# A change to a kernel

A Trainium2 kernel in raw Bass for eight cores. Each change is traced through the code before it is run; then its result is given, and at the end why.

## The inputs

From the reference program:

~~~python
kernel_name = 'mk_adaln_d1_jaxref_r4_1ace7e'
~~~

The reference program's inputs, by name, type and shape, before any split over the cores:

~~~text
L0_attn_hidden_states: float32 [4, 512, 1024]
L0_attn_in_proj_w: float32 [1024, 4096]
L0_attn_conv_w: float32 [2048, 4]
L0_attn_conv_b: float32 [2048]
L0_attn_x_proj_w: float32 [96, 2048]
L0_attn_dt_proj_w: float32 [2048, 64]
L0_attn_dt_bias: float32 [2048]
L0_attn_A_log: float32 [2048, 16]
L0_attn_D_param: float32 [2048]
L0_attn_out_proj_w: float32 [1024, 2048]
L0_attn_dt_ln_w: float32 [64]
L0_attn_B_ln_w: float32 [16]
L0_attn_C_ln_w: float32 [16]
L0_ffn_W_res: float32 [16, 1024]
L0_ffn_W_pre: float32 [4, 1024]
L0_ffn_W_post: float32 [4, 1024]
L0_ffn_H_res_base: float32 [4, 4]
L0_ffn_H_pre_base: float32 [4]
L0_ffn_H_post_base: float32 [4]
L0_ffn_gate: float32 [1]
L0_ffn_W_branch: float32 [256, 256]
L0_c: float32 [4, 1024]
L0_wmod: float32 [1024, 6144]
~~~

## The kernel

This version passes the check below. Parts that the changes do not touch are left out, as marked.

~~~python
from contextlib import ExitStack
import concourse.bass as bass
from concourse import mybir
F32, F32R = mybir.dt.float32, mybir.dt.float32r
ALU = mybir.AluOpType
ACT = mybir.ActivationFunctionType
AX = mybir.AxisListType.X
CORES = 8
P = 128
B, L, H = 4, 512, 1024
DIN, N, K, R = 2048, 16, 4, 64
TM = B * L // CORES
T = 2 * TM
M0 = T - TM
TT, MT = T // P, TM // P
KH, KD = H // P, DIN // P
E = R + 2 * N
S, C = 4, 256
NL = S * S + 2 * S
# ... lines 20 to 39 stand in the diff
OUT_STEP = 2
PASSES = ((0, 0), (0, 1), (1, 0))
ON_PE = 3
BALANCE_ASK = 7
class Steps:
    def __init__(self, eng, sem):
        self.eng, self.sem, self.n = eng, sem, 0
    def mark(self, ins):
        ins.then_inc(self.sem, 1)
        self.n += 1
# ... lines 50 to 78 stand in the diff
        with ExitStack() as first:
            def part(name, shape):
                return first.enter_context(nc.sbuf_tensor(name, shape, F32R))
            hT_parts = [part(f"hT_part{i}", [P, KH, T]) for i in range(2)]
            pairs = [part(f"w_parts{i}", [P, 2, H]) for i in range(HEAD - 1)]
            part("x_proj_place", [P, KD // 2, TM])
# ... lines 85 to 95 stand in the diff
        tmp = sb("tmp", [P, 6, T])
# ... lines 97 to 105 stand in the diff
        dtb = sb("dtb", [P, KD])
        alog = sb("alog", [P, KD, N])
        dsc = sb("dsc", [P, KD])
        dpw = sb("dpw", [R, DIN])
# ... lines 110 to 116 stand in the diff
        wlg = sb("wlg", [P, KH, NL])
# ... lines 118 to 135 stand in the diff
        modw = [dt_sb[:, 4 * r:4 * r + 4].rearrange("p (i a) t -> p i (a t)", i=2) for r in range(4)]
        c_bc, c_th, junk = (tmp[:, 2 * i:2 * i + 2].rearrange("p a t -> p (a t)") for i in range(3))
        signs = [tmp[:, 2 * i:2 * i + 2].rearrange("p a t -> p (a t)") for i in range(2)]
        cacc, cth = [tmp[:, i] for i in range(2)], [tmp[:, 2 + i] for i in range(2)]
        e_, e1_, l_ = ([tmp[:, 2 * k + i] for i in range(2)] for k in range(3))
# ... lines 141 to 150 stand in the diff
            return wring[:, i % WR]
# ... lines 152 to 156 left out
        h2 = dt_sb[:, 4:8].rearrange("p (q a) t -> p q (a t)", q=MT)
# ... lines 158 to 168 stand in the diff
        Pb, Eb = (xc_sb[:, 9, 64 + 16 * i:64 + 16 * i + MT * 2 * S] for i in range(2))
# ... lines 170 to 174 left out
        def slot_in(prefix, ring, i):
            return s[f"{prefix}{i % ring}"], 16 * (i // ring + 1)
        @block.sync
        def _(sp):
# ... lines 179 to 183 left out
            def load_mod_cols(k):
                if k >= 4:
                    sp.wait_ge(s["modc_done"], k - 3)
                sp.dma_start(modw[k % 4], w_mod_cols[k]).then_inc(s[f"modw_in{k % 4}"], 16)
            def used(i):
                if i < W_Z:
                    return s["w_split"], i - W_X + 1
# ... lines 191 to 198 stand in the diff
                    sp.wait_ge(*used(i - WR))
                if i < W_MOD:
                    src = w_in[i].rearrange("p k c -> p (k c)")
                elif i < W_OUT:
                    src = w_mod[(i - W_MOD) // QUARTERS, (i - W_MOD) % QUARTERS]
                else:
                    src = w_out[i - W_OUT]
                sem, _ = slot_in("w_in", WR, i)
# ... lines 207 to 215 stand in the diff
            load_mod_cols(1)
# ... lines 217 to 229 left out
            for dst, src in later:
# ... lines 231 to 238 stand in the diff
            loaded = W_Z + WR
# ... lines 240 to 250 stand in the diff
            sp.dma_start(out[0], x1[:, 0]).then_inc(s["out_st"], 16)
            sp.wait_ge(s["out_ready"], ON_PE)
            sp.dma_start(out[1], x1[:, 1]).then_inc(s["out_st"], 16)
            sp.wait_ge(s["out_st"], 16 * MT)
        @block.tensor
        def _(pe):
# ... lines 257 to 290 left out
            for kt in range(HEAD, KD):
# ... lines 292 to 295 left out
                else:
                    ssm(2 * (kt - HEAD))
# ... lines 298 to 327 stand in the diff
                    pe.wait_ge(s["sum_done"], MT * (N * (g + 1) - 1) + tt + 1)
# ... lines 329 to 364 stand in the diff
                        mm = pe.matmul(ps[2 * tt + half][:], z_sb[:, kt, tt * P:(tt + 1) * P],
                                       wslot(W_OUT + kt)[:, half * 512:(half + 1) * 512], start=(kt == 0), stop=(kt == KD - 1))
                        if kt == KD - 1:
                            mm.then_inc(s["out_mm"], 1)
                if MT - 1 in tiles and kt < KD - 1:
# ... lines 370 to 384 stand in the diff
            for tt in range(MT):
                for kt in range(KD - GK, KD):
                    project_out(kt, [tt])
            for tt in range(MT):
                pe.wait_ge(s["h2_done"], tt + 1)
                for j in range(2):
                    bank = 4 + j
# ... lines 392 to 423 left out
        def _(act):
            own = Steps(act, s["act_own"])
# ... lines 426 to 462 left out
            act.activation(ssq[0:E, :], ps[6][0:E, :], ACT.Square).then_inc(s["ssq_done"], 1)
            act.wait_ge(s["ms_done"], 1)
            own.link(act.activation(ssq[0:E, :], ps[7][0:E, :], ACT.Ln))
            act.activation(ssq[0:E, :], ssq[0:E, :], ACT.Exp, scale=-0.5).then_inc(s["rstd_rms"], 1)
# ... lines 467 to 522 stand in the diff
                own.link(act.activation(sm[:, 1, tt:tt + 1], sm[:, 0, tt:tt + 1], ACT.Ln))
                act.activation(sm[:, 1, tt:tt + 1], sm[:, 1, tt:tt + 1], ACT.Exp, scale=-0.5).then_inc(s["rstd2_ready"], 1)
# ... lines 525 to 527 left out
                act.activation(sq_out, h2[:, tt], ACT.Square, accum_out=Lall[:, tt, NL:NL + 1]).then_inc(s["ssq2_done"], 1)
# ... lines 529 to 565 left out
        def _(pool):
            def split_w(kt):
                pool.wait_ge(s["w_high"], kt + 1)
                pool.tensor_tensor(w_parts(kt)[:, 1], wslot(W_X + kt), w_parts(kt)[:, 0].bitcast(F32), ALU.subtract).then_inc(s["w_split"], 1)
# ... lines 570 to 573 left out
                pool.tensor_tensor(hT_parts[1][:, k, :], hT[:, k, :], hT_parts[0][:, k, :].bitcast(F32), ALU.subtract).then_inc(s["hT_split"], 1)
# ... lines 575 to 578 left out
                    split_w(HEAD)
# ... lines 580 to 596 stand in the diff
            for tt in range(MT):
# ... lines 598 to 602 left out
                pool.tensor_tensor(yp[:, tt], yp[:, tt], rows[:, 3], ALU.mult).then_inc(s["pool_own"], 1)
# ... lines 604 to 606 left out
        def _(dve):
            own = Steps(dve, s["dve_own"])
            def ts(out_, in_, a, b_, op0, op1=None):
                return dve.tensor_scalar(out_, in_, a, b_, op0, op1) if op1 is not None else dve.tensor_scalar(out_, in_, a, None, op0)
            def newton(r, v, t):
                own.link(dve.tensor_tensor(t, r, r, ALU.mult))
                own.link(dve.tensor_tensor(t, t, v, ALU.mult))
# ... lines 614 to 619 stand in the diff
            dve.scalar_tensor_tensor(ccol[:, 1], ccol[:, 1], 1.0, ccol[:, 0], ALU.add, ALU.mult).then_inc(s["silu_c"], 1)
            for tt in range(TT):
                dve.wait_ge(s[f"x_in{tt}"], 16)
                for half in range(2):
                    ins = dve.bn_stats(st[:, tt, half, :], x4[:, tt, 512 * half:512 * half + 512])
# ... lines 625 to 650 left out
                dve.tensor_copy(w_parts(kt)[:, 0], wslot(W_X + kt)).then_inc(s["w_high"], 1)
# ... lines 652 to 655 left out
                dve.tensor_copy(hT_parts[0][:, k, :], hT[:, k, :]).then_inc(s["hT_high"], 1)
# ... lines 657 to 666 left out
            dve.wait_ge(s["conv_in"], 16 * 4)
# ... lines 668 to 674 stand in the diff
            own.link(ts(gcol[:, 3:4], gcol[:, 2:3], -1.0, 1.0, ALU.mult, ALU.add))
# ... lines 676 to 695 left out
            def softplus(kt, part):
                i = kt % 2
                if part == 0:
                    dve.wait_ge(s["l_ready"], kt + 1)
                    own.mark(dve.scalar_tensor_tensor(e1_[i], e1_[i], 1.0, e_[i], ALU.subtract, ALU.subtract))
                elif part == 1:
                    dve.wait_ge(s["dve_own"], own.n)
                    own.mark(dve.tensor_tensor(l_[i], l_[i], e1_[i], ALU.subtract))
# ... lines 704 to 730 stand in the diff
                    ins = dve.scalar_tensor_tensor(ysum(g, tt), ps[4 + tt][:], c, ysum(g, tt), ALU.mult, ALU.add)
                ins.then_inc(s["sum_done"], 1)
            def silu_z(g):
                dve.wait_ge(s["tanh_z"], g + 1)
                dve.scalar_tensor_tensor(zgroup(g), zth[:], 1.0, zgroup(g), ALU.add, ALU.mult).then_inc(s["z_silu"], 1)
# ... lines 736 to 747 left out
            def floor_row(r, sign, part, done):
# ... lines 749 to 753 left out
                dve.wait_ge(s["dve_own"], own.n)
                if part == 1:
                    own.mark(dve.scalar_tensor_tensor(g, g, -1.0, g, ALU.mult, ALU.max))
                elif part == 2:
# ... lines 758 to 778 stand in the diff
                if step:
# ... lines 780 to 783 left out
                scan(GK * step + 3)
# ... lines 785 to 797 stand in the diff
                    floor_row(0, signs[0], n - FLOOR_STEP, "ga_ready")
# ... lines 799 to 913 left out
def kernel(**inputs):
# ... lines 915 to 918 left out
    att = {k[len("L0_attn_"):]: v for k, v in a.items() if k.startswith("L0_attn_")}
# ... lines 920 to 925 stand in the diff
    averages[E] = EPS_RMS
    w_mod = a["L0_wmod"]
    shared = {
# ... lines 929 to 932 left out
        "x_proj": cols(att["x_proj_w"].T, KD),
# ... lines 934 to 939 stand in the diff
        "averages": averages,
# ... lines 941 to 949 left out
    halves = L // TM
    maps = []
    for core in range(CORES):
        b, half = divmod(core, halves)
# ... lines 954 to 960 stand in the diff
        own = {k: np.ascontiguousarray(v) for k, v in own.items()}
# ... lines 962 to 965 left out
    build(nc, out=out, **args)
    r = run(nc, maps, core_ids=list(range(CORES)))
    return np.concatenate([r.results[core]["out_y"].reshape(TM, H) for core in range(CORES)]).reshape(B, L, H)
~~~

## The check

Each version is built for the chip and then run in the instruction-level simulator with its race detector on. The run must end, and the outputs must be finite and agree with the reference within bounds. A version can fail by a data race, a semaphore race, a deadlock, NaN or inf, wrong values, a read of memory that it has not written, or a refusal by the build. The simulator fills memory that was never written with NaN and refuses most reads of bytes that still belong to an earlier tile. The race detector takes semaphore waits and drains, with what follows from them, as order. Queue order serves between TensorE's matmuls and transposes, except in the row-tile case below; on another engine it does not order a compute instruction's write after an earlier compute instruction's read, whatever the distance. It also counts as data races, when nothing orders them, two engines on one PSUM bank and 32-partition quadrant, reads included; two matmuls from different row tiles of one tiling mode into one bank and quadrant; and two Pool instructions in which different Q7 cores both read or both write the same 16 partitions, the cores being counted from each operand's start partition. A wait on an engine's compute instruction covers its earlier compute instructions. Most reads of SBUF or PSUM bytes last written under another tensor's name are refused, padding included.

## Change 1, to the kernel above

~~~diff
--- before.py
+++ after.py
@@ -20,20 +20,24 @@
 ITERS, REFRESH, TAU = 50, 16, 0.1
 EPS_LN, EPS_RMS, EPS_FFN = 1e-5, 1e-6, 1.1920929e-07
 G_MIN = 0.25
-A_LEAST = 1e-24
-RESET = 1e28
+OFF_DIAGONAL = -1e4
 GK = 4
 NG = KD // GK
 STEPS = NG * N
-HR, VR, UR, BR, WR = 6, 4, 8, 4, 5
+QN = 4
+QUADS = NG * N // QN
+UNITS = 4 * QUADS
+KR = P // 2
+HR, VR, UR, BR, WR, ER, AR = 8, 2, 8, 4, 5, 2, 2
 HEAD = 4
 EXTRA = 2
 OTHER_MOD = 8
 QUARTERS = 4
 W_X, W_Z, W_MOD, W_OUT = 0, KD, 2 * KD, 2 * KD + OTHER_MOD * QUARTERS
 W_ALL = W_OUT + KD
-DT_GAP = 3
-DT_LAG = 2
+Z_FIRST = 4
+EARLY_UNITS = 6
+MOD_STEP = 31
 GATE_STEP = 1
 TANH_STEP, SILU_STEP = 12, 15
 FLOOR_STEP = 4
@@ -50,29 +54,54 @@
     def link(self, ins):
         self.mark(ins)
         self.eng.wait_ge(self.sem, self.n)
-def z_units(step):
-    g, n = divmod(step, N)
-    first = 4 if g == 0 else GATE_STEP + 1
-    return [g * KD // 2 + n - first] if g < 2 and first <= n < first + KD // 2 else []
-def mod_units(step):
-    g, n = divmod(step, N)
-    after_z = GATE_STEP + 1 + KD // 2
-    early = N - after_z
-    if g == 1 and n >= after_z:
-        return [n - after_z]
-    i = early + 2 * (n - GATE_STEP - 1)
-    return [i, i + 1] if g == 2 and early <= i < OTHER_MOD * QUARTERS else []
-def dt_units(step):
-    g, n = divmod(step, N)
-    return [GK * (g + 1) + n // DT_GAP] if g + 1 < NG and n % DT_GAP == 0 and n < DT_GAP * GK else []
+def units_by(step):
+    if step < -1:
+        return QN
+    return EARLY_UNITS if step < 0 else min(UNITS, 8 + 56 * step // 47)
+def prefix_units(step):
+    return range(units_by(step - 1), units_by(step))
+def unit_place(k):
+    quad, i = divmod(k, 4)
+    g, q = divmod(quad, N // QN)
+    pair, tt = divmod(i, 2)
+    return quad, g, q, pair, tt
+def full_quads(step):
+    return [k // 4 for k in prefix_units(step) if k % 4 == 3]
+def z_halves(step):
+    halves = []
+    for kt in range(Z_FIRST, KD):
+        first = 1 + 12 * (kt - Z_FIRST) // 5
+        if first <= step <= first + 1:
+            halves.append((kt, step - first))
+    return halves
+def dt_step(kt):
+    c = kt - GK
+    return 2 * c if c < GK else 3 * c - 3
+def dt_units(step, lag=0):
+    return [kt for kt in range(GK, KD) if dt_step(kt) + lag == step]
+def u_units(step):
+    units = []
+    for kt in range(GK, KD):
+        g = kt // GK
+        free = N * (g - 1) + 1 + kt % GK if g >= 2 else 0
+        if max(dt_step(kt) + 3, free) == step:
+            units.append(kt)
+    return units
+def part_units(step):
+    m, odd = divmod(step - MOD_STEP, 2)
+    return [m] if 0 <= m < OTHER_MOD and not odd else []
+def sum_units(step):
+    return part_units(step - 1)
 def out_units(step):
     g, n = divmod(step, N)
     return [n - OUT_STEP] if g == NG - 1 and OUT_STEP <= n < OUT_STEP + KD - GK else []
 def loads_used(step):
-    return W_Z + sum(len(z_units(i)) + len(mod_units(i)) + len(out_units(i)) for i in range(step))
-def build(nc, x, ident, carry, c_row, c_cols, w_in, conv_w, conv_b, x_proj, dt_proj, dt_bias, A_log, D_param,
+    z = sum(half for i in range(step) for _, half in z_halves(i))
+    mod = sum(len(part_units(i)) for i in range(step))
+    return W_Z + Z_FIRST + z + mod * QUARTERS + sum(len(out_units(i)) for i in range(step))
+def build(nc, x, ident, carry, c_row, c_cols, w_in, conv_w, conv_b, x_proj, dt_proj, dt_bias, A_log, A_diag, D_param,
           w_out, ln_w, averages, w_mod_cols, w_mod, W_logits, bases, gate, W_branch, out):
-    b_rows = nc.dram_tensor("b_rows", (N, T), F32).ap()
+    b_rows = nc.dram_tensor("b_rows", (N, TM), F32).ap()
     with ExitStack() as ctx:
         def sb(name, shape):
             return ctx.enter_context(nc.sbuf_tensor(name, shape, F32))
@@ -85,11 +114,13 @@
             pairs.append(part(f"w_parts{HEAD - 1}", [P, 2, H]))
             part("xc_place", [P, HEAD, T])
             pairs += [part(f"w_parts{HEAD + i}", [P, 2, H]) for i in range(EXTRA)]
-        u_sb = sb("u_sb", [P, UR, T])
-        vy = sb("vy", [P, VR + 2 * MT, T])
-        hring = sb("hring", [P, HR, T])
+        u_sb = sb("u_sb", [P, UR, TM])
+        hring = sb("hring", [P, HR, TM])
+        vy = sb("vy", [P, 2 * VR + 2 * MT, T])
         zth = sb("zth", [P, GK, TM])
-        bbc = sb("bbc", [P, BR, T])
+        bbc = sb("bbc", [P, BR, TM])
+        a_diag = sb("a_diag", [P, AR, GK * QN * KR])
+        ering = sb("ering", [P, ER, 2 * QN * P])
         z_sb = sb("z_sb", [P, KD, TM])
         xc_sb = sb("xc_sb", [P, KD, T])
         dt_sb = sb("dt_sb", [P, KD, T])
@@ -97,9 +128,14 @@
         wring = sb("wring", [P, WR, H])
         hT = sb("hT", [P, KH, T])
         idn = sb("idn", [P, P])
-        flags = sb("flags", [P, 2])
+        flags = sb("flags", [P, 1])
+        corner = sb("corner", [P, P])
+        ones = sb("ones", [P, 1])
+        u_pre = sb("u_pre", [P, 2, TM])
+        h0_rows = sb("h0_rows", [P, T])
+        h0 = sb("h0", [P, QUADS, QN, GK])
         ccol = sb("ccol", [P, 2, KH])
-        ccb = sb("ccb", [P, KH, P])
+        ccb = sb("ccb", [P, KH, 32])
         modc = sb("modc", [P, 2, KH])
         cw = sb("cw", [P, KD, K])
         cb = sb("cb", [P, KD])
@@ -110,7 +146,7 @@
         lnw = sb("lnw", [E, 1])
         avg = sb("avg", [E + 1, E])
         nrm = sb("nrm", [E + 1, T])
-        ccm = sb("ccm", [P, MT, 2 * N])
+        ccm = sb("ccm", [P, TT, 2 * N])
         st = sb("st", [P, TT, 2, 6])
         mv = sb("mv", [P, TT, 2])
         sm = sb("sm", [P, 3, TT])
@@ -118,18 +154,21 @@
         base = sb("base", [P, NL])
         gcol = sb("gcol", [P, 4])
         wbr = sb("wbr", [P, C // P, C])
-        ps = [ctx.enter_context(nc.psum_tensor(f"bank{i}", [P, T], F32)) for i in range(6)]
+        x_pair = ctx.enter_context(nc.psum_tensor("x_pair", [P, 2, T], F32))
+        ps = [x_pair[:, i] for i in range(2)]
+        ps += [ctx.enter_context(nc.psum_tensor(f"bank{i}", [P, T], F32)) for i in range(2, 6)]
         pair = ctx.enter_context(nc.psum_tensor("bank_pair", [P, 2, T], F32))
         ps += [pair[:, i] for i in range(2)]
         c_ps = pair[:].rearrange("p a t -> p (a t)")
         names = """early_in conv_in later_in x_in0 x_in1 x_in2 x_in3 modw_in0 modw_in1 modw_in2 modw_in3 w_in0 w_in1 w_in2
-            w_in3 w_in4 mod_part out_used tanh_c silu_c rates gate_exp var_ready rstd_ready xn_done xn_turned hT_done modc_done
+            w_in3 w_in4 out_used tanh_c silu_c rates gate_exp var_ready rstd_ready xn_done xn_turned hT_done modc_done
             tail_cut x_proj_done tap_done conv_done tanh_done xc_done ssm_done ssq_done ms_done rstd_rms nrm_done
-            b_st c_turned c_done dt_mm l_ready dt_done u_done dt_ready b_in0 b_in1 b_in2 b_in3 da_ready v_ready
+            b_st c_turned c_done dt_mm l_ready dt_done u_done b_in0 b_in1 b_in2 b_in3 da_ready v_ready
             scan_done h_turned sum_done z_mm z_ev mod_mm mod_ev conv_w_ready tanh_z z_silu y_turned gate_read gate_done out_mm
             xres_in ga_ready gb_ready var2_ready rstd2_ready h2_done ssq2_done h2_turned h2_ev logit_mm logit_ev ask answer
             pre_diag pre_turned pre_ev branch_mm y_scaled x1_done mix_diag mix_mm out_ready out_st ccb_done
-            act_own pool_own dve_own w_high w_split hT_high hT_split""".split()
+            act_own pool_own dve_own a_in0 a_in1 a_ready s_done upre_done u_turned ut_ready dt_read x_mm parts_ready sum_mm
+            e_ready w_ready c_mm c_ev h0_mm h0_ready corner_done w_high w_split hT_high hT_split""".split()
         s = {n: ctx.enter_context(nc.semaphore(n)) for n in names}
         x4 = vy[:].rearrange("p (q a) t -> p q (a t)", q=TT)
         xn = xc_sb[:, KD // 2:KD].rearrange("p (q a) t -> p q (a t)", q=TT)
@@ -141,10 +180,18 @@
         rows = hT[:].rearrange("p (r a) t -> p r (a t)", r=4)
         xpw = z_sb[:, 0:KD * E // TM].rearrange("p a t -> p (a t)").rearrange("p (k e) -> p k e", e=E)
         ssq = tmp[0:E + 1, 4]
-        def vslot(i):
-            return vy[:, i % VR]
+        def vslot(step):
+            return vy[:, 2 * (step % VR):2 * (step % VR) + 2].rearrange("p a (b t) -> p (a b) t", t=TM)
         def ysum(g, tt):
-            return vy[:, VR + (g % 2) * MT + tt]
+            return vy[:, 2 * VR + (g % 2) * MT + tt]
+        def suffix(kt):
+            return xc_sb[:, kt, 0:M0]
+        def u_turned(kt):
+            return dt_sb[:, kt, 0:M0]
+        def rates_of(quad):
+            return a_diag[:, quad % AR].rearrange("p (j n c) -> p j n c", j=GK, n=QN)
+        def weighted(k):
+            return ering[:, k % ER].rearrange("p (j n d) -> p j n d", j=2, n=QN)
         def zgroup(g):
             return z_sb[:, GK * g:GK * g + GK]
         def wslot(i):
@@ -158,11 +205,12 @@
         h2T = dt_sb[:, 8:12].rearrange("p a (b t) -> p (a b) t", t=TM)
         prod = dt_sb[:, 12:14]
         preT = dt_sb[:, 12].rearrange("p (q c) -> p q c", q=MT)
-        sq_out = hring[:, 0:2].rearrange("p a t -> p (a t)")
-        yp = hring[:, 2:6].rearrange("p (q a) t -> p q (a t)", q=MT)
+        sq_out = hring[:, 0:4].rearrange("p a t -> p (a t)")
+        yp = ering
+        mod_parts = tmp[:, 0]
         gated = [t.rearrange("p (i a) t -> p i (a t)", i=S) for t in (vy[:, 0:8], xc_sb[:, 0:8])]
         diag = tmp[:].rearrange("p a (b c) -> p (a b) c", c=P)
-        xres = u_sb[:, 0:4].rearrange("p (q a) t -> p q (a t)", q=MT)
+        xres = a_diag
         Tb = xc_sb[:, 8, 0:MT * S * S]
         Kb, Zb = (ps[6 + i][:, 0:MT * S * S] for i in range(2))
         Ub, Vb, Mb, Sb_, ub, vb, lnu, lnv = (xc_sb[:, 9, 8 * i:8 * i + MT * S] for i in range(8))
@@ -191,8 +239,7 @@
                 if i < W_MOD:
                     return s["z_mm"], i - W_Z + 1
                 if i < W_OUT:
-                    m, q = divmod(i - W_MOD, QUARTERS)
-                    return (s["mod_mm"], m + 1) if q == QUARTERS - 1 else (s["mod_part"], m * (QUARTERS - 1) + q + 1)
+                    return s["mod_mm"], (i - W_MOD) // QUARTERS + 1
                 return s["out_used"], i - W_OUT + 1
             def load_w(i):
                 if i >= WR:
@@ -207,9 +254,14 @@
                 sp.dma_start(wslot(i), src).then_inc(sem, 16)
             def load_b(step):
                 if step >= BR:
-                    sp.wait_ge(s["v_ready"], GK * (step - BR + 1))
+                    sp.wait_ge(s["v_ready"], step - BR + 1)
                 sem, _ = slot_in("b_in", BR, step)
                 sp.dma_start(bbc[:, step % BR], b_rows[step % N].partition_broadcast(P)).then_inc(sem, 16)
+            def load_rates(quad):
+                if quad >= AR:
+                    sp.wait_ge(s["e_ready"], 4 * (quad - AR + 1))
+                sem, _ = slot_in("a_in", AR, quad)
+                sp.dma_start(a_diag[:, quad % AR], A_diag[quad]).then_inc(sem, 16)
             load_mod_cols(0)
             load_w(0)
             load_w(1)
@@ -231,8 +283,11 @@
                 sp.dma_start(dst, src).then_inc(s["later_in"], 16)
             for i in range(HEAD + 1, W_Z + WR):
                 load_w(i)
+            sp.wait_ge(s["x_proj_done"], KD)
+            for quad in range(AR):
+                load_rates(quad)
             sp.wait_ge(s["nrm_done"], 1)
-            sp.dma_start(b_rows, nrm[R:R + N, :]).then_inc(s["b_st"], 16)
+            sp.dma_start(b_rows, nrm[R:R + N, M0:T]).then_inc(s["b_st"], 16)
             sp.wait_ge(s["b_st"], 16)
             for step in range(BR):
                 load_b(step)
@@ -240,11 +295,15 @@
             for step in range(STEPS):
                 if step and step + BR - 1 < STEPS:
                     load_b(step + BR - 1)
+                for quad in full_quads(step - 4):
+                    if quad + AR < QUADS:
+                        load_rates(quad + AR)
                 while loaded < min(W_ALL, loads_used(step) + WR):
                     load_w(loaded)
                     loaded += 1
-                if step == (NG - 1) * N + 1:
-                    sp.dma_start(xres, x[TT - MT:TT].rearrange("q p h -> p q h")).then_inc(s["xres_in"], 16)
+                if step == (NG - 1) * N + 4:
+                    sp.wait_ge(s["e_ready"], UNITS)
+                    sp.dma_start(xres[:], x[TT - MT:TT].rearrange("q p h -> p q h")).then_inc(s["xres_in"], 16)
             for i in range(loaded, W_ALL):
                 load_w(i)
             sp.wait_ge(s["out_ready"], 1)
@@ -298,30 +357,111 @@
                     ssm(2 * (kt - HEAD) + 1)
             for kt in range(KD - 2, KD):
                 ssm(kt)
+            DT_BANK = [0, 1, 4, 5]
+            in_pair = []
+            in_mid = []
+            def pair_free():
+                if in_pair:
+                    pe.wait_ge(*in_pair.pop())
+            def mid_free():
+                if in_mid:
+                    pe.wait_ge(*in_mid.pop())
+            def early_z(kt):
+                pe.wait_ge(*slot_in("w_in", WR, W_Z + kt))
+                if kt >= 2:
+                    pe.wait_ge(s["z_ev"], kt - 1)
+                for k in range(KH):
+                    mm = pe.matmul(ps[2 + kt % 2][:, 0:TM], wslot(W_Z + kt)[:, k * P:(k + 1) * P], hT[:, k, M0:T],
+                                   start=(k == 0), stop=(k == KH - 1))
+                mm.then_inc(s["z_mm"], 1)
+            def dt_product(kt):
+                if kt >= GK:
+                    pair_free()
+                bank = DT_BANK[kt] if kt < GK else 0
+                pe.matmul(ps[bank][:], dpw[:, kt * P:(kt + 1) * P], nrm[0:R, :], start=True, stop=True).then_inc(s["dt_mm"], 1)
+                if kt >= GK:
+                    in_pair.append((s["dt_read"], kt + 1))
+            def turn_u(kt, dst):
+                pe.wait_ge(s["upre_done"], kt + 1)
+                for tt in range(MT):
+                    mm = pe.transpose(dst[:, tt * P:(tt + 1) * P], u_pre[:, kt % 2, tt * P:(tt + 1) * P], idn[:])
+                mm.then_inc(s["u_turned"], 1)
+            def exponents(k):
+                quad, g, q, half, tt = unit_place(k)
+                if k % 4 == 0:
+                    pe.wait_ge(s["a_ready"], quad + 1)
+                pe.wait_ge(s["s_done"], GK * g + 2 * half + 2)
+                pair_free()
+                for j in range(2):
+                    kt = GK * g + 2 * half + j
+                    for r in range(2):
+                        rows_ = slice(r * KR, (r + 1) * KR)
+                        mm = pe.matmul(ps[r][:, j * TM:(j + 1) * TM], suffix(kt)[rows_, tt * P:(tt + 1) * P],
+                                       rates_of(quad)[rows_, 2 * half + j], start=True, stop=True)
+                mm.then_inc(s["x_mm"], 1)
+                in_pair.append((s["e_ready"], k + 1))
+            def contract(k):
+                quad, g, q, half, tt = unit_place(k)
+                pe.wait_ge(s["w_ready"], k + 1)
+                if k % 4 == 0 and quad:
+                    pe.wait_ge(s["c_ev"], quad)
+                for j in range(2):
+                    lo = 32 * (2 * half + j)
+                    mm = pe.matmul(ps[2][lo:lo + 32, :], ccm[:, tt, :], weighted(k)[:, j], start=(tt == 0), stop=(tt == 1))
+                mm.then_inc(s["c_mm"], 1)
+            def pick_h0(quad):
+                q = quad % (N // QN)
+                pe.wait_ge(s["c_ev"], quad + 1)
+                mid_free()
+                for i in range(QN):
+                    n = QN * q + i
+                    mm = pe.matmul(ps[3][:, TM + i * GK:TM + (i + 1) * GK], h0_rows[:, i * P:(i + 1) * P], idn[:, n::32],
+                                   start=True, stop=True)
+                mm.then_inc(s["h0_mm"], 1)
+                in_mid.append((s["h0_ready"], quad + 1))
+            early_z(0)
             pe.wait_ge(s["ssq_done"], 1)
             pe.matmul(ps[7][0:E, :], avg[:], ssq, start=True, stop=True).then_inc(s["ms_done"], 1)
+            early_z(1)
             pe.wait_ge(s["nrm_done"], 1)
-            def dt_product(kt):
-                if kt >= 2:
-                    pe.wait_ge(s["dt_done"], kt - 1)
-                pe.matmul(ps[kt % 2][:], dpw[:, kt * P:(kt + 1) * P], nrm[0:R, :], start=True, stop=True).then_inc(s["dt_mm"], 1)
-            dt_product(0)
-            for tt in range(MT):
-                mm = pe.transpose(ps[3][:, tt * 2 * N:(tt + 1) * 2 * N], nrm[R:E, M0 + tt * P:M0 + (tt + 1) * P], idn[R:E, R:E])
+            for kt in range(GK):
+                dt_product(kt)
+            for tt in range(TT):
+                mm = pe.transpose(ps[7][:, tt * 2 * N:(tt + 1) * 2 * N], nrm[R:E, tt * P:(tt + 1) * P], idn[R:E, R:E])
             mm.then_inc(s["c_turned"], 1)
-            for kt in range(1, GK):
-                dt_product(kt)
+            early_z(2)
+            for kt in range(2):
+                turn_u(kt, ps[6][:, kt * TM:(kt + 1) * TM])
+            pe.wait_ge(s["dt_read"], 2)
+            exponents(0)
+            early_z(3)
+            exponents(1)
+            pe.wait_ge(s["c_done"], 2)
+            for kt in range(2, GK):
+                turn_u(kt, ps[7][:, (kt - 2) * TM:(kt - 1) * TM])
+            exponents(2)
+            pe.wait_ge(s["z_ev"], Z_FIRST)
+            contract(0)
+            exponents(3)
+            contract(1)
+            exponents(4)
+            contract(2)
+            exponents(5)
+            contract(3)
+            pick_h0(0)
             def turn_h(step):
                 pe.wait_ge(s["scan_done"], GK * (step + 1))
                 for tt in range(MT):
                     if step:
                         pe.wait_ge(s["sum_done"], MT * (step - 1) + tt + 1)
                     g, n = divmod(step, N)
+                    if step == 0:
+                        pe.wait_ge(s["dt_read"], GK)
                     if n == 0 and g:
                         pe.wait_ge(s["gate_read"], GK * (MT * (g - 1) + tt + 1))
                     for j in range(GK):
                         mm = pe.transpose(ps[4 + tt][:, j * P:(j + 1) * P],
-                                          hring[:, (GK * step + j) % HR, M0 + tt * P:M0 + (tt + 1) * P], idn[:])
+                                          hring[:, (GK * step + j) % HR, tt * P:(tt + 1) * P], idn[:])
                     mm.then_inc(s["h_turned"], 1)
             def turn_y(g):
                 for tt in range(MT):
@@ -329,36 +469,41 @@
                     for j in range(GK):
                         mm = pe.transpose(ps[4 + tt][:, j * P:(j + 1) * P], ysum(g, tt)[:, j * P:(j + 1) * P], idn[:])
                     mm.then_inc(s["y_turned"], 1)
-            def project_z(kt):
-                pe.wait_ge(*slot_in("w_in", WR, W_Z + kt))
-                if kt >= 2:
-                    pe.wait_ge(s["z_ev"], kt - 1)
-                elif kt == 1:
-                    pe.wait_ge(s["c_done"], 1)
-                for k in range(KH):
-                    mm = pe.matmul(ps[2 + kt % 2][:, 0:TM], wslot(W_Z + kt)[:, k * P:(k + 1) * P], hT[:, k, M0:T],
+            def project_z(kt, half):
+                if half == 0:
+                    pe.wait_ge(*slot_in("w_in", WR, W_Z + kt))
+                mid_free()
+                for k in range(half * KH // 2, (half + 1) * KH // 2):
+                    mm = pe.matmul(ps[3][:, 0:TM], wslot(W_Z + kt)[:, k * P:(k + 1) * P], hT[:, k, M0:T],
                                    start=(k == 0), stop=(k == KH - 1))
-                mm.then_inc(s["z_mm"], 1)
-            def mod_rows(i):
-                m, q = divmod(i, QUARTERS)
-                if q == 0:
-                    if m == 0:
-                        pe.wait_ge(s["ccb_done"], 1)
-                    if m < 2:
-                        pe.wait_ge(s["z_ev"], KD)
-                    else:
-                        pe.wait_ge(s["mod_ev"], m - 1)
-                pe.wait_ge(*slot_in("w_in", WR, W_MOD + i))
+                if half == 1:
+                    mm.then_inc(s["z_mm"], 1)
+                    in_mid.append((s["z_ev"], kt + 1))
+            def mod_part(m):
+                if m == 0:
+                    pe.wait_ge(s["ccb_done"], 1)
+                for i in range(QUARTERS):
+                    pe.wait_ge(*slot_in("w_in", WR, W_MOD + QUARTERS * m + i))
+                pair_free()
                 for a in range(KH // QUARTERS):
-                    k = q * (KH // QUARTERS) + a
-                    mm = pe.matmul(ps[2 + m % 2][:], ccb[:, k, :], wslot(W_MOD + i)[:, a * 512:(a + 1) * 512], start=(k == 0), stop=(k == KH - 1))
-                mm.then_inc(s["mod_mm" if q == QUARTERS - 1 else "mod_part"], 1)
+                    for i in range(QUARTERS):
+                        k = i * (KH // QUARTERS) + a
+                        mm = pe.matmul(ps[0][32 * i:32 * i + 32, :], ccb[:, k, :], wslot(W_MOD + QUARTERS * m + i)[:, a * 512:(a + 1) * 512],
+                                       start=(a == 0), stop=(a == KH // QUARTERS - 1))
+                mm.then_inc(s["mod_mm"], 1)
+                in_pair.append((s["parts_ready"], m + 1))
+            def mod_sum(m):
+                if m == 0:
+                    pe.wait_ge(s["corner_done"], 4)
+                pair_free()
+                pe.matmul(ps[0][:], corner[:], mod_parts, start=True, stop=True).then_inc(s["sum_mm"], 1)
+                in_pair.append((s["mod_ev"], m + 1))
             def project_out(kt, tiles):
                 pe.wait_ge(*slot_in("w_in", WR, W_OUT + kt))
                 if kt == 0:
-                    pe.wait_ge(s["dt_done"], KD)
-                    pe.wait_ge(s["z_ev"], KD)
-                    pe.wait_ge(s["mod_ev"], OTHER_MOD)
+                    pe.wait_ge(s["h0_ready"], QUADS)
+                    pair_free()
+                    mid_free()
                 for tt in tiles:
                     pe.wait_ge(s["gate_done"], MT * (kt // GK) + tt + 1)
                     for half in range(2):
@@ -370,15 +515,31 @@
                     mm.then_inc(s["out_used"], 1)
             for step in range(STEPS):
                 g, n = divmod(step, N)
-                for kt in dt_units(step):
-                    dt_product(kt)
                 if g and n == 0:
                     turn_y(g - 1)
                 turn_h(step)
-                for kt in z_units(step):
-                    project_z(kt)
-                for i in mod_units(step):
-                    mod_rows(i)
+                units = prefix_units(step)
+                for k in units[:1]:
+                    exponents(k)
+                for k in prefix_units(step - 1):
+                    contract(k)
+                for quad in full_quads(step - 2):
+                    if quad:
+                        pick_h0(quad)
+                for kt, half in z_halves(step):
+                    project_z(kt, half)
+                for kt in dt_units(step):
+                    dt_product(kt)
+                for kt in dt_units(step, 3):
+                    pair_free()
+                    turn_u(kt, ps[0])
+                    in_pair.append((s["ut_ready"], kt + 1))
+                for m in part_units(step):
+                    mod_part(m)
+                for m in sum_units(step):
+                    mod_sum(m)
+                for k in units[1:]:
+                    exponents(k)
                 for kt in out_units(step):
                     project_out(kt, range(MT))
             turn_y(NG - 1)
@@ -467,56 +628,129 @@
             def log_part(kt):
                 i = kt % 2
                 act.wait_ge(s["dt_mm"], kt + 1)
+                src = ps[(0, 1, 4, 5)[kt] if kt < GK else 0]
                 if kt >= 2:
                     act.wait_ge(s["dt_done"], kt - 1)
-                own.link(act.activation(e_[i], ps[i][:], ACT.Abs, bias=dtb[:, kt:kt + 1]))
+                own.mark(act.activation(e_[i], src[:], ACT.Abs, bias=dtb[:, kt:kt + 1]))
+                act.activation(dt_sb[:, kt], src[:], ACT.Relu, bias=dtb[:, kt:kt + 1]).then_inc(s["dt_read"], 1)
+                act.wait_ge(s["act_own"], own.n)
                 own.link(act.activation(e_[i], e_[i], ACT.Exp, scale=-1.0))
                 own.link(act.activation(e1_[i], e_[i], ACT.Identity, bias=1.0))
-                act.activation(dt_sb[:, kt], ps[i][:], ACT.Relu, bias=dtb[:, kt:kt + 1])
                 act.activation(l_[i], e1_[i], ACT.Ln).then_inc(s["l_ready"], 1)
             def copy_z(kt):
                 act.wait_ge(s["z_mm"], kt + 1)
-                act.activation(z_sb[:, kt], ps[2 + kt % 2][:, 0:TM], ACT.Copy).then_inc(s["z_ev"], 1)
-            def copy_mod(m):
+                bank = 2 + kt % 2 if kt < Z_FIRST else 3
+                act.activation(z_sb[:, kt], ps[bank][:, 0:TM], ACT.Copy).then_inc(s["z_ev"], 1)
+            def exp_rates(quad):
+                act.wait_ge(*slot_in("a_in", AR, quad))
+                act.activation(a_diag[:, quad % AR], a_diag[:, quad % AR], ACT.Exp).then_inc(s["a_ready"], 1)
+            def copy_turned(kt, src):
+                act.wait_ge(s["u_turned"], kt + 1)
+                act.activation(u_turned(kt), src, ACT.Copy).then_inc(s["ut_ready"], 1)
+            def exponentials(k):
+                act.wait_ge(s["x_mm"], k + 1)
+                if k >= ER:
+                    act.wait_ge(s["c_mm"], k - ER + 1)
+                act.activation(ering[:, k % ER].rearrange("p (c r j) -> p r c j", r=2, j=KR),
+                               x_pair[:].rearrange("p r (c j) -> p r c j", j=KR), ACT.Exp, scale=-1.0).then_inc(s["e_ready"], 1)
+            def take_rows(quad):
+                act.wait_ge(s["c_mm"], 4 * quad + 4)
+                if quad:
+                    act.wait_ge(s["h0_mm"], quad)
+                act.activation(h0_rows[:], ps[2][:], ACT.Copy).then_inc(s["c_ev"], 1)
+            def take_h0(quad):
+                act.wait_ge(s["h0_mm"], quad + 1)
+                act.activation(h0[:, quad], ps[3][:, TM:TM + QN * GK].rearrange("p (n j) -> p n j", n=QN), ACT.Copy).then_inc(s["h0_ready"], 1)
+            def take_parts(m):
                 act.wait_ge(s["mod_mm"], m + 1)
                 if m == 0:
+                    act.wait_ge(s["dt_done"], KD - 1)
+                act.activation(mod_parts, ps[0][:], ACT.Copy).then_inc(s["parts_ready"], 1)
+            def copy_mod(m):
+                act.wait_ge(s["sum_mm"], m + 1)
+                if m == 0:
                     act.wait_ge(s["z_mm"], KD)
-                act.activation(rows[:, m // 2, (m % 2) * 512:(m % 2 + 1) * 512], ps[2 + m % 2][:], ACT.Identity,
+                act.activation(rows[:, m // 2, (m % 2) * 512:(m % 2 + 1) * 512], ps[0][:], ACT.Identity,
                                bias=1.0 if m // 2 == 2 else 0.0, scale=0.5).then_inc(s["mod_ev"], 1)
-            def decay(step, j):
+            def decay(step, half):
                 g, n = divmod(step, N)
-                i, kt = GK * step + j, GK * g + j
-                if n == 0:
-                    act.wait_ge(s["dt_ready"], kt + 1)
-                if i >= 2:
-                    act.wait_ge(s["scan_done"], i - 1)
-                act.activation(ps[6 + i % 2][:], dt_sb[:, kt, :], ACT.Exp, scale=alog[:, kt, n:n + 1]).then_inc(s["da_ready"], 1)
+                if step:
+                    act.wait_ge(s["scan_done"], GK * (step - 1) + 2 * half + 2)
+                for j in range(2):
+                    kt = GK * g + 2 * half + j
+                    if n == 0:
+                        act.wait_ge(s["dt_done"], kt + 1)
+                    ins = act.activation(ps[6 + half][:, j * TM:(j + 1) * TM], dt_sb[:, kt, M0:T], ACT.Exp, scale=alog[:, kt, n:n + 1])
+                ins.then_inc(s["da_ready"], 1)
             def tanh_of_z(g):
                 act.preload_act_table_set("exp_and_others")
                 if g:
                     act.wait_ge(s["gate_done"], MT * g)
                 act.activation(zth[:], zgroup(g), ACT.Tanh, scale=0.5).then_inc(s["tanh_z"], 1)
+                if g < 2:
+                    act.preload_act_table_set("natural_log_exp_and_others")
+            for quad in range(AR):
+                exp_rates(quad)
+            copy_z(0)
             log_part(0)
+            copy_z(1)
             act.wait_ge(s["c_turned"], 1)
-            act.activation(ccm[:], ps[3][:, 0:MT * 2 * N].rearrange("p (q c) -> p q c", q=MT), ACT.Copy).then_inc(s["c_done"], 1)
+            act.activation(ccm[:, 0:MT], ps[7][:, 0:MT * 2 * N].rearrange("p (q c) -> p q c", q=MT), ACT.Copy, scale=flags[:, 0:1]
+                           ).then_inc(s["c_done"], 1)
+            act.activation(ccm[:, MT:TT], ps[7][:, MT * 2 * N:TT * 2 * N].rearrange("p (q c) -> p q c", q=MT), ACT.Copy
+                           ).then_inc(s["c_done"], 1)
             log_part(1)
-            for step in range(STEPS):
+            log_part(2)
+            copy_z(2)
+            for kt in range(2):
+                copy_turned(kt, ps[6][:, kt * TM:(kt + 1) * TM])
+            exponentials(0)
+            log_part(3)
+            copy_z(3)
+            exponentials(1)
+            for kt in range(2, GK):
+                copy_turned(kt, ps[7][:, (kt - 2) * TM:(kt - 1) * TM])
+            exponentials(2)
+            exponentials(3)
+            decay(0, 0)
+            decay(0, 1)
+            exponentials(4)
+            take_rows(0)
+            take_h0(0)
+            exponentials(5)
+            for step in range(1, STEPS + 2):
                 g, n = divmod(step, N)
-                for j in range(GK):
-                    decay(step, j)
-                    if step == 0 and j + 2 < GK:
-                        log_part(j + 2)
-                    if n == TANH_STEP and j == 0:
+                if step < STEPS:
+                    decay(step, 0)
+                units = prefix_units(step - 2) if step > 1 else ()
+                for k in units[:1]:
+                    exponentials(k)
+                if step < STEPS:
+                    decay(step, 1)
+                    if n == TANH_STEP:
                         tanh_of_z(g)
-                for kt in dt_units(step - 1):
-                    if kt % GK == 0 and g:
-                        act.preload_act_table_set("natural_log_exp_and_others")
+                for kt in dt_units(step - 2):
                     log_part(kt)
-                for kt in z_units(step - 2):
-                    copy_z(kt)
-                for i in mod_units(step - 2):
-                    if i % QUARTERS == QUARTERS - 1:
-                        copy_mod(i // QUARTERS)
+                for kt in dt_units(step - 2, 3):
+                    copy_turned(kt, ps[0][:, 0:M0])
+                for m in part_units(step - 2):
+                    take_parts(m)
+                for m in sum_units(step - 2):
+                    copy_mod(m)
+                for k in units[1:]:
+                    exponentials(k)
+                for quad in full_quads(step - 3):
+                    if quad:
+                        take_rows(quad)
+                for quad in full_quads(step - 4):
+                    if quad:
+                        take_h0(quad)
+                for kt, half in z_halves(step - 2):
+                    if half:
+                        copy_z(kt)
+                for k in prefix_units(step - 1):
+                    if k % 4 == 0 and k // 4 >= AR:
+                        exp_rates(k // 4)
             act.preload_act_table_set("natural_log_exp_and_others")
             for tt in range(MT):
                 act.wait_ge(s["var2_ready"], tt + 1)
@@ -580,17 +814,32 @@
             for kt in range(HEAD + 1, KD):
                 split_w(kt)
             pool.wait_ge(s["silu_c"], 2)
-            pool.tensor_copy(ccb[:], ccol[:, 1].rearrange("p (k o) -> p k o", o=1).to_broadcast([P, KH, P])).then_inc(s["ccb_done"], 1)
-            for step in range(STEPS):
+            pool.tensor_copy(ccb[:], ccol[:, 1].rearrange("p (k o) -> p k o", o=1).to_broadcast([P, KH, 32])).then_inc(s["ccb_done"], 1)
+            def weigh(k):
+                quad, g, q, half, tt = unit_place(k)
+                lo = GK * g + 2 * half
+                pool.wait_ge(s["e_ready"], k + 1)
+                u = dt_sb[:, lo:lo + 2, tt * P:(tt + 1) * P].rearrange("p j (o d) -> p j o d", o=1).to_broadcast([P, 2, QN, P])
+                pool.tensor_tensor(weighted(k), weighted(k), u, ALU.mult).then_inc(s["w_ready"], 1)
+            def make_v(step):
                 g, n = divmod(step, N)
                 pool.wait_ge(*slot_in("b_in", BR, step))
-                for j in range(GK):
-                    i, kt = GK * step + j, GK * g + j
-                    if n == 0:
-                        pool.wait_ge(s["u_done"], kt + 1)
-                    if i >= VR:
-                        pool.wait_ge(s["scan_done"], i - VR + 1)
-                    pool.tensor_tensor(vslot(i), u_sb[:, kt % UR], bbc[:, step % BR], ALU.mult).then_inc(s["v_ready"], 1)
+                if n == 0:
+                    pool.wait_ge(s["u_done"], GK * (g + 1))
+                if step >= VR:
+                    pool.wait_ge(s["scan_done"], GK * (step - VR + 1))
+                lo = GK * g % UR
+                b = bbc[:, step % BR].rearrange("p (o t) -> p o t", o=1).to_broadcast([P, GK, TM])
+                pool.tensor_tensor(vslot(step), u_sb[:, lo:lo + GK], b, ALU.mult).then_inc(s["v_ready"], 1)
+            weigh(0)
+            weigh(1)
+            make_v(0)
+            weigh(2)
+            weigh(3)
+            for step in range(1, STEPS):
+                make_v(step)
+                for k in prefix_units(step - 2):
+                    weigh(k)
             pool.wait_ge(s["gb_ready"], 1)
             pool.wait_ge(s["h2_done"], MT)
             pool.wait_ge(s["ask"], BALANCE_ASK)
@@ -614,6 +863,11 @@
                 own.link(ts(t, t, -0.5, 1.5, ALU.mult, ALU.add))
                 own.link(dve.tensor_tensor(r, r, t, ALU.mult))
             dve.memset(nrm[E:E + 1, :], 1.0)
+            own.mark(dve.memset(ones[:], 1.0))
+            own.mark(dve.memset(corner[:], 0.0))
+            dve.wait_ge(s["dve_own"], own.n)
+            for i in range(4):
+                dve.memset(corner[32 * i:32 * i + 1, :], 1.0).then_inc(s["corner_done"], 1)
             dve.wait_ge(s["early_in"], 16 * 4)
             dve.wait_ge(s["tanh_c"], 2)
             dve.scalar_tensor_tensor(c_ps, c_th, 1.0, c_bc, ALU.add, ALU.mult).then_inc(s["silu_c"], 1)
@@ -668,7 +922,7 @@
             ts(cw[:], cw[:], 0.5, None, ALU.mult).then_inc(s["conv_w_ready"], 1)
             ts(cb[:], cb[:], 0.5, None, ALU.mult).then_inc(s["conv_w_ready"], 1)
             dve.wait_ge(s["rates"], 1)
-            own.mark(ts(alog[:], alog[:], A_LEAST, -1.0, ALU.max, ALU.mult))
+            own.mark(ts(alog[:], alog[:], -1.0, None, ALU.mult))
             dve.wait_ge(s["gate_exp"], 1)
             own.link(ts(gcol[:, 1:2], gcol[:, 1:2], 1.0, None, ALU.add))
             own.link(dve.reciprocal(gcol[:, 2:3], gcol[:, 1:2]))
@@ -704,27 +958,40 @@
                 else:
                     dve.wait_ge(s["dve_own"], own.n)
                     dve.tensor_tensor(dt_sb[:, kt], dt_sb[:, kt], l_[i], ALU.add).then_inc(s["dt_done"], 1)
+            def suffix_sums(kt):
+                dve.wait_ge(s["dt_done"], kt + 1)
+                if kt >= 2:
+                    dve.wait_ge(s["u_turned"], kt - 1)
+                own.mark(dve.tensor_tensor(u_pre[:, kt % 2], dt_sb[:, kt, 0:M0], xc_sb[:, kt, 0:M0], ALU.mult))
+                dve.wait_ge(s["dve_own"], own.n)
+                own.mark(dve.memset(xc_sb[:, kt, M0 - 1:M0], 0.0))
+                dve.tensor_tensor_scan(xc_sb[:, kt, M0 - 2::-1], ones[:, 0:1].to_broadcast([P, M0 - 1]), dt_sb[:, kt, M0 - 1:0:-1], 0.0, ALU.mult, ALU.add
+                                       ).then_inc(s["s_done"], 1)
             def make_u(kt):
                 dve.wait_ge(s["dt_done"], kt + 1)
                 if kt >= UR:
-                    dve.wait_ge(s["v_ready"], GK * N * (kt // GK - 1))
-                dve.tensor_tensor(u_sb[:, kt % UR], dt_sb[:, kt], xc_sb[:, kt], ALU.mult).then_inc(s["u_done"], 1)
-            def reset_state(kt):
-                dve.wait_ge(s["u_done"], kt + 1)
-                ts(dt_sb[:, kt, M0:M0 + 1], dt_sb[:, kt, M0:M0 + 1], flags[:, 1:2], None, ALU.add).then_inc(s["dt_ready"], 1)
+                    dve.wait_ge(s["v_ready"], N * (kt // GK - 1))
+                dve.tensor_tensor(u_sb[:, kt % UR], dt_sb[:, kt, M0:T], xc_sb[:, kt, M0:T], ALU.mult).then_inc(s["u_done"], 1)
             def scan(i):
-                step = i // GK
-                dve.wait_ge(s["v_ready"], i + 1)
-                dve.wait_ge(s["da_ready"], i + 1)
+                step, j = divmod(i, GK)
+                g, n = divmod(step, N)
+                if j == 0:
+                    dve.wait_ge(s["v_ready"], step + 1)
+                    if n % QN == 0:
+                        dve.wait_ge(s["h0_ready"], step // QN + 1)
+                if j % 2 == 0:
+                    dve.wait_ge(s["da_ready"], i // 2 + 1)
                 if i >= HR:
                     dve.wait_ge(s["h_turned"], MT * ((i - HR) // GK + 1))
-                dve.tensor_tensor_scan(hring[:, i % HR], ps[6 + i % 2][:], vslot(i), 0.0, ALU.mult, ALU.add).then_inc(s["scan_done"], 1)
+                bank, half = 6 + j // 2, j % 2
+                dve.tensor_tensor_scan(hring[:, i % HR], ps[bank][:, half * TM:(half + 1) * TM], vslot(step)[:, j], h0[:, step // QN, n % QN, j:j + 1],
+                                       ALU.mult, ALU.add).then_inc(s["scan_done"], 1)
             def add_state(step, tt):
                 g, n = divmod(step, N)
                 dve.wait_ge(s["h_turned"], MT * step + tt + 1)
                 if step == 0:
-                    dve.wait_ge(s["c_done"], 1)
-                c = ccm[:, tt, N + n:N + n + 1]
+                    dve.wait_ge(s["c_done"], 2)
+                c = ccm[:, MT + tt, N + n:N + n + 1]
                 if n == 0:
                     ins = ts(ysum(g, tt), ps[4 + tt][:], c, None, ALU.mult)
                 else:
@@ -758,21 +1025,15 @@
                     own.mark(ts(g, g, G_MIN, None, ALU.max))
                 else:
                     dve.scalar_tensor_tensor(g, sign, -1.0, g, ALU.add, ALU.mult).then_inc(s[done], 1)
-            def time_step(kt):
+            for kt in range(GK):
                 for part in range(3):
                     softplus(kt, part)
+                suffix_sums(kt)
                 make_u(kt)
-                reset_state(kt)
-            time_step(0)
-            time_step(1)
             for step in range(STEPS):
                 g, n = divmod(step, N)
                 scan(GK * step)
-                if step == 0:
-                    time_step(2)
                 scan(GK * step + 1)
-                if step == 0:
-                    time_step(3)
                 if g and n == GATE_STEP:
                     for tt in range(MT):
                         skip(g - 1, tt)
@@ -785,13 +1046,14 @@
                 if g and n == GATE_STEP + 1:
                     for tt in range(MT):
                         gate_sums(g - 1, tt)
-                for j in range(GK if g + 1 < NG else 0):
-                    kt, part = GK * (g + 1) + j, n - DT_GAP * j - DT_LAG
-                    if 0 <= part < 3:
-                        softplus(kt, part)
-                    if part == 3:
-                        make_u(kt)
-                        reset_state(kt)
+                for kt in dt_units(step, 2):
+                    softplus(kt, 0)
+                    softplus(kt, 1)
+                for kt in dt_units(step, 3):
+                    softplus(kt, 2)
+                    suffix_sums(kt)
+                for kt in u_units(step):
+                    make_u(kt)
                 if n == SILU_STEP:
                     silu_z(g)
                 if g == NG - 1 and FLOOR_STEP <= n < FLOOR_STEP + 4:
@@ -920,6 +1182,11 @@
     ffn = {k[len("L0_ffn_"):]: v for k, v in a.items() if k.startswith("L0_ffn_")}
     def cols(w, k):
         return w.reshape(k, P, *w.shape[1:]).swapaxes(0, 1)
+    def diagonal(w):
+        d = np.full((NG, N // QN, 2, KR, GK, QN, KR), OFF_DIAGONAL, np.float32)
+        for c in range(KR):
+            d[:, :, :, c, :, :, c] = w.reshape(NG, GK, 2, KR, N // QN, QN)[:, :, :, c].transpose(0, 3, 2, 1, 4)
+        return d.reshape(QUADS, P, GK * QN * KR)
     averages = np.zeros((E + 1, E), np.float32)
     for lo, hi in ((0, R), (R, R + N), (R + N, E)):
         averages[lo:hi, lo:hi] = 1.0 / (hi - lo)
@@ -934,6 +1201,7 @@
         "dt_proj": att["dt_proj_w"].T,
         "dt_bias": cols(att["dt_bias"], KD),
         "A_log": cols(att["A_log"], KD),
+        "A_diag": diagonal(att["A_log"]),
         "D_param": cols(att["D_param"], KD),
         "w_out": att["out_proj_w"].T.reshape(KD, P, H),
         "ln_w": np.concatenate([att["dt_ln_w"], att["B_ln_w"], att["C_ln_w"]]).reshape(E, 1),
@@ -954,7 +1222,7 @@
         tokens = att["hidden_states"][b].reshape(halves, TM, H)
         own = {
             "x": np.concatenate([tokens[0], tokens[half]]).reshape(TT, P, H),
-            "carry": np.tile(np.array([[1.0, 0.0] if half else [0.0, RESET]], np.float32), (P, 1)),
+            "carry": np.full((P, 1), 1.0 if half else 0.0, np.float32),
             "c_row": a["L0_c"][b],
             "c_cols": a["L0_c"][b].reshape(KH, P).T,
         }
~~~

### Trace

1. Hunks in order.
- Constants and helpers: VR becomes 2 and HR 8; adds ER, AR, QN and unit schedules (`units_by`, `z_halves`, `dt_step`).
- `build`: `A_diag` argument; `b_rows` is (N, TM).
- SBUF: u_sb, hring, bbc resized; a_diag, ering, corner, ones, u_pre, h0_rows, h0 added; ccb, ccm, flags resized.
- PSUM: banks 0 and 1 become `x_pair`.
- Semaphores: `mod_part`, `dt_ready` dropped; a_in*, a_ready, s_done, upre_done, u_turned, ut_ready, dt_read, x_mm, parts_ready, sum_mm, e_ready, w_ready, c_mm, c_ev, h0_mm, h0_ready, corner_done added.
- Views: vslot, suffix, u_turned, rates_of, weighted; yp on ering, xres on a_diag.
- SP: `load_rates`, whole-step `v_ready` counts, moved xres load.
- PE: early z, `turn_u`, `exponents`, `contract`, `pick_h0`, halved z, mod parts.
- ACT, Pool, DVE: the matching producers and consumers.
- Host: `diagonal`, `carry`.

2. Does the overlay of the `first` stack still line up? The parts before `x_proj_place` take 32 + 24 = 56 KiB. New tensors before z_sb: u_sb 8, hring 8, vy (2*2+4)*2 = 16, zth 4, bbc 4, a_diag 8, ering 8, in all 56 KiB. z_sb therefore stays on `x_proj_place`, and vy stays at 16 to 32 KiB.

3. Space in bytes. Large tensors: 56+16+32+32+12+20+16 = 184 KiB = 188416. Small ones: idn 512, flags 4, corner 512, ones 4, u_pre 2048, h0_rows 2048, h0 1024, ccol 64, ccb 1024, modc 64, cw 256, cb 64, dtb 64, alog 1024, dsc 64, dpw 8192, lnw 4, avg 384, nrm 2048, ccm 512, st 192, mv 32, sm 48, wlg 768, base 96, gcol 16, wbr 2048, in all 23116. The total is 211532 against about 208 KiB, which the Trainium skill's SBUF page gives as usable. It fits with about 1,300 bytes left; padding five small tensors to 32 bytes costs about 116. PSUM is 2+4+2 = 8 banks.

4. Operands. `exponents` takes 64 rows by 128 columns from `suffix(kt)` and [64, 4, 64] = 256 moving columns; r = 0 writes bank 0 and r = 1 bank 1, so the two row tiles never share a bank. The Pool product is [P, 2, 4, 128] on each side, three free dims, all in SBUF. `contract` writes 32-partition quadrants at lo = 0, 32, 64, 96. The scan output `xc_sb[:, kt, M0 - 2::-1]` has 255 elements, equal to `dt_sb[:, kt, M0 - 1:0:-1]`. These shapes match.

5. Follow the PE prologue. After `early_z(1)` it waits for `nrm_done`, runs `dt_product(0..3)` into banks 0, 1, 4, 5, transposes nrm into bank 7, runs `early_z(2)` and then `turn_u(0, ...)`. Its first line is `pe.wait_ge(s["upre_done"], kt + 1)`, so upre_done >= 1 for kt = 0.

6. Who increments `upre_done`? The producer of u_pre is DVE, in `suffix_sums`: `own.mark(dve.tensor_tensor(u_pre[:, kt % 2], ...))`. `mark` does `ins.then_inc(self.sem, 1)` with sem = `dve_own`. The next instruction is `own.mark(dve.memset(xc_sb[:, kt, M0 - 1:M0], 0.0))`, again `dve_own`. The scan ends in `.then_inc(s["s_done"], 1)`. None of the three raises `upre_done`.

7. Could another line raise it? Added lines containing `upre_done` are the names list and the wait in `turn_u`. The name is new, absent from the old names string, so no unchanged left-out line can use it as a key: the old build, which passes, had no such entry. Added increments elsewhere: corner_done, s_done, u_done, scan_done on DVE; w_ready, v_ready on Pool; dt_read, l_ready, ut_ready, a_ready, e_ready, c_ev, h0_ready, parts_ready, mod_ev, da_ready on ACT; x_mm, c_mm, h0_mm, u_turned, sum_mm, mod_mm on PE. `upre_done` stays 0.

8. What stops? PE stands at `turn_u(0)` for ever. ACT runs log_part(0), the ccm copies, log_part(1), log_part(2), copy_z(2), then `copy_turned(0, ...)` waits for `u_turned` >= 1, which only `turn_u` raises. ACT's log_part(2) needs dt_done >= 1, which DVE gives. DVE runs kt = 0 and 1, then needs l_ready 3, which log_part(2) supplies; `suffix_sums(2)` waits for `u_turned` >= 1 and stops. Pool's `weigh(0)` waits for `e_ready`, which needs x_mm from `exponents(0)`, after the stopped PE instruction. SP runs out of slots later. No engine can release PE.

9. Is a race certain before that point? a_diag is loaded after `x_proj_done` >= KD, and its bytes at 40 to 48 KiB held w_parts. Those are read by the x products, which precede x_proj in the dependency chain. dt banks 0, 1, 4, 5 are written after `nrm_done`. `early_z` writes banks 2 and 3 before `ssq_done`; their earlier users are in left-out lines, so nothing is concluded. Inside `suffix_sums` the product reads xc before the memset, and `dve.wait_ge(s["dve_own"], own.n)` orders them. The scan does not touch the memset's element. No race is shown by printed lines.

10. A later place: bank 3. z for kt = 4 runs half 0 at step 1 and half 1 at step 2. `prefix_units(0)` = 6, 7, so `full_quads(0)` = [1] and step 2 issues `pick_h0(1)` before `project_z(4, 1)`. Its matmuls have `start=True` on 128 partitions of `ps[3][:, TM + ...]`. The Trainium skill's PSUM page says such a matmul clears the written bits of the whole bank in the quadrants it writes, so the k = 4 matmul with start false overwrites the first half's sum. The units also fill quads at steps 4, 7, 14, 21 and 24, each inside an open z group, spoiling kt 6, 7, 10, 13 and 14. This would give wrong values, but only at loop steps that come after the prologue.

11. Ranking. The missing `upre_done` increment is met first, on every schedule, before the main loop starts; the bank 3 clearing lies behind it and is never reached. Forecast: the run hangs with PE waiting for `upre_done` >= 1, ACT and DVE waiting for `u_turned`, and Pool waiting for `e_ready`.

Verdict before the run: it deadlocks (chance of passing: 2 in 100).

### Result

The version deadlocked.

~~~text
DeadlockException: Deadlock detected!
simulate(): machine quiescent with 25 timeline(s) still parked — deadlock:
  core 0 I-139: parked on SemWait { wait: SyncWait { sync_type: semaphore, id: 154, ant_name: Some("z_mm"), wait_mode: sem_ge_imm, wait_value: Some(4), wait_reg: None }, receive_overhead_ns: 0 }
  core 0 I-3113: parked on SemWait { wait: SyncWait { sync_type: semaphore, id: 197, ant_name: Some("u_turned"), wait_mode: sem_ge_imm, wait_value: Some(1), wait_reg: None }, receive_overhead_ns: 8 }
  core 0 I-4186: parked on SemWait { wait: SyncWait { sync_type: semaphore, id: 203, ant_name: Some("e_ready"), wait_mode: sem_ge_imm, wait_value: Some(1), wait_reg: None }, receive_overhead_ns: 35 }
  core 0 I-4872: parked on SemWait { wait: SyncWait { sync_type: semaphore, id: 197, ant_name: Some("u_turned"), wait_mode: sem_ge_imm, wait_value: Some(1), wait_reg: None }, receive_overhead_ns: 7 }
[cut]
~~~

## Trying a fix

Steps 5 to 8 found it: PE's `upre_done` wait (cut) leaves ACT and DVE at `u_turned` 1, Pool at `e_ready` 1, SP at `z_mm` 4. Waiting for `s_done` covers product and scan, so `copy_turned` cannot overwrite what the scan reads. Step 10's bank 3 slip is mended too.

~~~diff
--- before.py
+++ after.py
@@ -57,5 +57,5 @@
 def units_by(step):
     if step < -1:
-        return QN
+        return QN if step == -2 else 0
     return EARLY_UNITS if step < 0 else min(UNITS, 8 + 56 * step // 47)
 def prefix_units(step):
@@ -71,5 +71,5 @@
     halves = []
     for kt in range(Z_FIRST, KD):
-        first = 1 + 12 * (kt - Z_FIRST) // 5
+        first = 1 + (12 * (kt - Z_FIRST) - 1) // 5
         if first <= step <= first + 1:
             halves.append((kt, step - first))
@@ -168,5 +168,5 @@
             xres_in ga_ready gb_ready var2_ready rstd2_ready h2_done ssq2_done h2_turned h2_ev logit_mm logit_ev ask answer
             pre_diag pre_turned pre_ev branch_mm y_scaled x1_done mix_diag mix_mm out_ready out_st ccb_done
-            act_own pool_own dve_own a_in0 a_in1 a_ready s_done upre_done u_turned ut_ready dt_read x_mm parts_ready sum_mm
+            act_own pool_own dve_own a_in0 a_in1 a_ready s_done u_turned ut_ready dt_read x_mm parts_ready sum_mm
             e_ready w_ready c_mm c_ev h0_mm h0_ready corner_done w_high w_split hT_high hT_split""".split()
         s = {n: ctx.enter_context(nc.semaphore(n)) for n in names}
@@ -383,5 +383,5 @@
                     in_pair.append((s["dt_read"], kt + 1))
             def turn_u(kt, dst):
-                pe.wait_ge(s["upre_done"], kt + 1)
+                pe.wait_ge(s["s_done"], kt + 1)
                 for tt in range(MT):
                     mm = pe.transpose(dst[:, tt * P:(tt + 1) * P], u_pre[:, kt % 2, tt * P:(tt + 1) * P], idn[:])
@@ -524,7 +524,4 @@
                 for k in prefix_units(step - 1):
                     contract(k)
-                for quad in full_quads(step - 2):
-                    if quad:
-                        pick_h0(quad)
                 for kt, half in z_halves(step):
                     project_z(kt, half)
@@ -541,4 +538,7 @@
                 for k in units[1:]:
                     exponents(k)
+                for quad in full_quads(step - 2):
+                    if quad:
+                        pick_h0(quad)
                 for kt in out_units(step):
                     project_out(kt, range(MT))
@@ -703,4 +703,5 @@
             log_part(2)
             copy_z(2)
+            act.wait_ge(s["u_turned"], 2)
             for kt in range(2):
                 copy_turned(kt, ps[6][:, kt * TM:(kt + 1) * TM])
@@ -709,4 +710,5 @@
             copy_z(3)
             exponentials(1)
+            act.wait_ge(s["u_turned"], GK)
             for kt in range(2, GK):
                 copy_turned(kt, ps[7][:, (kt - 2) * TM:(kt - 1) * TM])
@@ -730,4 +732,7 @@
                     if n == TANH_STEP:
                         tanh_of_z(g)
+                for quad in full_quads(step - 3):
+                    if quad:
+                        take_rows(quad)
                 for kt in dt_units(step - 2):
                     log_part(kt)
@@ -740,13 +745,10 @@
                 for k in units[1:]:
                     exponentials(k)
-                for quad in full_quads(step - 3):
-                    if quad:
-                        take_rows(quad)
+                for kt, half in z_halves(step - 2):
+                    if half:
+                        copy_z(kt)
                 for quad in full_quads(step - 4):
                     if quad:
                         take_h0(quad)
-                for kt, half in z_halves(step - 2):
-                    if half:
-                        copy_z(kt)
                 for k in prefix_units(step - 1):
                     if k % 4 == 0 and k // 4 >= AR:
~~~

The prologue gets past `turn_u`. Waits for `u_turned` 2 and 4 keep PE off banks 6 and 7 during ACT's copies. Quad 0 now reaches `full_quads(-2)`, so `load_rates(2)` runs. Picks follow each step's z half, and no z group opens at steps 2, 6, 9, 13, 16, 19, 23, 26 or 29. `take_rows` before `log_part` and `copy_z` before `take_h0` break waiting cycles. The risk is a further hidden cycle or a race with left-out lines. Chance of passing: 57 in 100.

The patched version passed the check.

The pass shows that the check finds no deadlock or race any more; the patched version was not run on a chip. The lost signal is cured. No run tested the schedule hunks alone, so none is proven necessary. Given up are the overlap of `turn_u` with its channel's suffix scan and, in the prologue, that of `turn_u(1)` with the copy of tile 0 and of `turn_u(3)` with the copy of tile 2. The z products of kt 4, kt 9 and kt 14 start one step earlier.

## Why change 1 failed

The rule comes from the code: a wait ends only if some instruction raises that very semaphore. `mark` raises the engine's own one, here `dve_own`, which orders DVE's steps but releases nobody else. Before the change there was no `u_pre` and no turned copy over `dt_sb`, so TensorE had no such signal to wait for. A chip would hang as well, since the code has no increment there either.

The trace in hindsight. The forecast was right. Steps 5 to 8 decided it. Step 9 has a false clause that changes nothing: only `early_z(0)`, into bank 2, precedes the wait for `ssq_done`, while `early_z(1)`, into bank 3, follows it. Step 7's list of added increments leaves out `dt_mm`, `z_mm` and `c_done` among others and counts `l_ready`, whose line is unchanged; its conclusion stands. Recounted: 211532 bytes; quads filling at 0, 4, 7, 14, 21 and 24 with `pick_h0` two steps later, at the second halves of kt 4, 6, 7, 10, 13 and 14.

Step 10 is right that on a chip the first matmul of `pick_h0` would clear an open group's bits, but even there the wrong values would not come out. At step 2 `project_z(4, 1)` first waits for `h0_ready` 2, whose `take_h0(1)` stands behind `log_part(5)` in ACT's order, and that needs `dt_product(5)`, behind the same wait in PE.

Other faults were missed, and the runs show none of them alone:
- `full_quads` does not yield quad 0, so `load_rates(2)` is never issued, and ACT's `exp_rates(2)` at step 2 could not go on.
- Had the product raised `upre_done`, `copy_turned` could in the prologue overwrite `dt_sb` during the scan's read (in the loop `decay`'s wait for `scan_done` orders the two).
- There it could also read bank 6 or 7 while PE turned the next tile into it.
- At step 12 `contract(20)` waits for `c_ev` 5, whose `take_rows(4)` stands behind `log_part(9)`, while `dt_product(9)` stands behind `contract(20)`.

The patched version mends all of these and passed. Step 7 reasons about left-out lines, soundly for a new name; step 9 leaves bank users open.

To carry over. When a change adds semaphore names, pair each new wait with the line that increments that very name, and suspect a producer marked on its engine's own ordering semaphore instead.
